# A change to a kernel

A Trainium2 kernel in raw Bass. Each change is traced through the code before it is run; then its result is given, and at the end why.

## The inputs

From the reference program:

~~~python
kernel_name = 'mk_seq_postln_d1_jaxref_r8_a45d28'
_drawn_inputs = setup_inputs
def setup_inputs(seed: int=0):
    np.random.seed(seed)
    _w = jnp.asarray
    def _L0_attn_setup():
        import jax, jax.numpy as jnp
        import numpy as np
        HEADS = 16
        DIM_HEAD = 64
        EPS = 1e-08
        key = jax.random.key(seed)
        ks = jax.random.split(key, 5)
        B, N, D = (2, 256, 128)
        inner = HEADS * DIM_HEAD
        return {'x': jax.random.normal(ks[0], (B, N, D), jnp.float32), 'Wq': jax.random.normal(ks[1], (D, inner), jnp.float32) * D ** (-0.5), 'Wkv': jax.random.normal(ks[2], (D, 2 * inner), jnp.float32) * D ** (-0.5), 'Wo': jax.random.normal(ks[3], (inner, D), jnp.float32) * inner ** (-0.5), 'bo': jax.random.normal(ks[4], (D,), jnp.float32) * 0.02}
    _L0_attn_in = _L0_attn_setup()
    def _L0_ffn_setup():
        import jax, jax.numpy as jnp
        import numpy as np
        DIM = 128
        def _reference_tuple_inner(x, W_r, W_k, W_v, mu_r, mu_k):
            B, T, C = x.shape
            x_prev = jnp.concatenate([jnp.zeros((B, 1, C), x.dtype), x[:, :-1, :]], axis=1)
            xr = mu_r * x + (1.0 - mu_r) * x_prev
            xk = mu_k * x + (1.0 - mu_k) * x_prev
            r = jax.nn.sigmoid(jnp.einsum('btc,dc->btd', xr, W_r))
            k = jnp.einsum('btc,dc->btd', xk, W_k)
            k_act = jnp.square(jax.nn.relu(k))
            out = r * jnp.einsum('btc,dc->btd', k_act, W_v)
            new_state = x[:, -1, :]
            return (out, new_state)
        key = jax.random.key(seed)
        ks = jax.random.split(key, 6)
        B, T, C = (8, 256, DIM)
        x = jax.random.normal(ks[0], (B, T, C), dtype=jnp.float32)
        s = 1.0 / np.sqrt(C)
        W_r = jax.random.uniform(ks[1], (C, C), jnp.float32, -s, s)
        W_k = jax.random.uniform(ks[2], (C, C), jnp.float32, -s, s)
        W_v = jax.random.uniform(ks[3], (C, C), jnp.float32, -s, s)
        mu_r = jax.random.uniform(ks[4], (C,), jnp.float32)
        mu_k = jax.random.uniform(ks[5], (C,), jnp.float32)
        return {'x': x, 'W_r': W_r, 'W_k': W_k, 'W_v': W_v, 'mu_r': mu_r, 'mu_k': mu_k}
    _L0_ffn_in = _L0_ffn_setup()
    _d = {'L0_attn_x': _L0_attn_in['x'], 'L0_attn_Wq': _L0_attn_in['Wq'], 'L0_attn_Wkv': _L0_attn_in['Wkv'], 'L0_attn_Wo': _L0_attn_in['Wo'], 'L0_attn_bo': _L0_attn_in['bo'], 'L0_ffn_W_r': _L0_ffn_in['W_r'], 'L0_ffn_W_k': _L0_ffn_in['W_k'], 'L0_ffn_W_v': _L0_ffn_in['W_v'], 'L0_ffn_mu_r': _L0_ffn_in['mu_r'], 'L0_ffn_mu_k': _L0_ffn_in['mu_k']}
    _x0 = _d['L0_attn_x']
    _d['L0_attn_x'] = jax.random.normal(jax.random.fold_in(jax.random.key(seed), 1), (4, 1024, 128), dtype=_x0.dtype)
    del _x0
    return _d
def setup_inputs(seed=0):
    import zlib
    import numpy as np
    out = dict(_drawn_inputs(seed))
    spreads = {}
    factors = {'L0_attn_bo': 2.765, 'L0_ffn_W_r': 3.168, 'L0_ffn_mu_r': 6.253}
    for name, (base, spread) in spreads.items():
        noise = np.random.default_rng([zlib.crc32(name.encode()), seed]).standard_normal(out[name].shape)
        drawn = base * np.exp(spread * noise) if base else spread * noise
        out[name] = jnp.asarray(drawn.astype(out[name].dtype))
    for name, factor in factors.items():
        out[name] = (out[name] * factor).astype(out[name].dtype)
    return out
~~~

## The kernel

This version passes the check below. Parts that the changes do not touch are left out, as marked.

~~~python
from contextlib import ExitStack
import concourse.bass as bass
from concourse import mybir
F32 = mybir.dt.float32
F32R = mybir.dt.float32r
ALU = mybir.AluOpType
ACT = mybir.ActivationFunctionType
P = 128
B, N, C = 4, 1024, 128
HEADS, DH = 16, 64
TILES = N // P
PAIRS = HEADS // 2
ALL_PAIRS = B * PAIRS
SLOTS = 2 * TILES
HALF = N // 2
# ... lines 16 to 54 stand in the diff
    return max(2 * b - 1, 0) if half == 0 else min(2 * b + 2, 2 * B - 1)
def at_least(eng, sem, value):
    if value <= 0:
        return
    eng.wait_ge(sem, value)
def build(nc, x, wq, wkv, wo, bo, w_r, w_k, w_v, mu_r, mu_k, out):
    r_dram = nc.dram_tensor("recips", [2, 2, N], F32).ap()
    with ExitStack() as ctx:
        def sb(name, shape, dt=F32):
            return ctx.enter_context(nc.sbuf_tensor(name, shape, dt))
        def psum(name, shape):
            return ctx.enter_context(nc.psum_tensor(name, shape, F32))
# ... lines 67 to 73 stand in the diff
        ks = sb("ks", [P, 2, 2, N], F32R)
        vs = sb("vs", [P, 2, TILES, 2, P])
        tile = sb("tile", [P, RING, N])
        neg_max = sb("neg_max", [P, RING])
        sums = sb("sums", [P, 2, 2, TILES])
        sums_eps = sb("sums_eps", [P, 2, 2, TILES])
        recips = sb("recips_sb", [P, 2, 2, TILES])
        pt0 = sb("pt0", [P, 2, 4, HALF])
        pt1 = sb("pt1", [P, 2, 8, HALF])
        ot = sb("ot", [P, N])
        rb = sb("rb", [P, N])
        y = sb("y", [P, B * N])
        x1t = sb("x1t", [P, 1 + N])
        full = [x1t[:, 1:1 + HALF], x1t[:, 1 + HALF:1 + N]]
        bo_col = sb("bo_col", [P, 1])
        small = sb("small", [P, 4])
        eps_col = sb("eps_col", [P, 1])
        ffn_t = sb("ffn_t", [P, 3, C])
        stats = sb("stats", [P, TILES, 6])
        mv = [sb(f"mv{n}", [P, TILES, 2]) for n in range(2)]
        dev = [sb(f"dev{n}", [P, TILES]) for n in range(2)]
        rstd = [sb(f"rstd{n}", [P, TILES]) for n in range(2)]
        ps_s = [psum("ps_s0", [P, N]), psum("ps_s1", [P, N])]
        ps_x = [psum(f"ps_x{n}", [P, HALF]) for n in range(NSHARED)]
# ... lines 98 to 116 stand in the diff
        s_wlo = sem("s_wlo")
        s_proj0 = sem("s_proj0")
        s_hi0 = sem("s_hi0")
        s_lo0 = sem("s_lo0")
        s_proj = sem("s_proj")
        s_full = sem("s_full")
        s_qkhi = sem("s_qkhi")
        s_qklo = sem("s_qklo")
        s_vproj = sem("s_vproj")
        s_vs = sem("s_vs")
        s_scores = sem("s_scores")
        s_evac = sem("s_evac")
        s_masked = sem("s_masked")
        s_exp = sem("s_exp")
        s_turned = [sem("s_turned0"), sem("s_turned1")]
        s_pt = [sem("s_pt0"), sem("s_pt1")]
        s_pv = sem("s_pv")
        s_ot = sem("s_ot")
        s_eps = sem("s_eps")
        s_recip = sem("s_recip")
        s_rdram = sem("s_rdram")
        s_rb = sem("s_rb")
# ... lines 139 to 144 stand in the diff
        f_dev = sem("f_dev")
        f_rstd = sem("f_rstd")
        f_x1 = sem("f_x1")
        f_x1t = sem("f_x1t")
        f_x1c = sem("f_x1c")
        f_prev = sem("f_prev")
        f_mix = sem("f_mix")
        f_k = sem("f_k")
        f_relu = sem("f_relu")
        f_act = sem("f_act")
        f_r = sem("f_r")
        f_sig = sem("f_sig")
        f_v = sem("f_v")
        f_gate = sem("f_gate")
        f_sum = sem("f_sum")
        f_fin = sem("f_fin")
        f_w = sem("f_w")
        f_wt = sem("f_wt")
        f_wc = sem("f_wc")
        f_stored = sem("f_stored")
        def tokens(cols):
            return cols.rearrange("p (t c) -> p t c", t=TILES)
        x1 = [tokens(tile[:, n, :]) for n in (0, 1)]
        gate = [tokens(tile[:, n, :]) for n in (2, 3)]
        flat0 = pt0[:, :, :, :].rearrange("p a j n -> p (a j n)")
        mix_r = [flat0[:, n * N:(n + 1) * N] for n in (0, 1)]
        mix_k = [flat0[:, n * N:(n + 1) * N] for n in (2, 3)]
        relu = [idle[:, n * N:(n + 1) * N] for n in (0, 1)]
        fin = [tokens(y[:, b * N:(b + 1) * N]) for b in range(B)]
        block = ctx.enter_context(nc.Block())
        @block.sync
        def _(sp):
# ... lines 177 to 196 stand in the diff
                sp.dma_start(r_dram[p % 2, :, :].rearrange("a (p t) -> p a t", p=P),
                             recips[:, p % 2, :, :]).then_inc(s_rdram, 16)
                sp.wait_ge(s_rdram, 16 * (p + 1))
                at_least(sp, s_norm, 2 * p)
                for a in range(2):
                    sp.dma_start(rb[a * DH:(a + 1) * DH, :], r_dram[p % 2, a, :].partition_broadcast(DH)
                                 ).then_inc(s_rb, 16)
            for b in range(B):
                sp.wait_ge(f_fin, b + 1)
                sp.dma_start(out[b, :, :].rearrange("(t p) c -> p t c", p=P), fin[b]).then_inc(f_stored, 16)
            sp.wait_ge(f_stored, 16 * B)
        @block.gpsimd
        def _(pool):
            pool.memset(ident[:, :], 0.0).then_inc(s_ident, 1)
            pool.memset(eps_col[:, :], EPS_LN).then_inc(s_ident, 1)
            pool.memset(x1t[:, 0:1], 0.0).then_inc(s_ident, 1)
            pool.wait_ge(s_ident, 3)
            pool.affine_select(out=ident[:, :], in_=ident[:, :], compare_op=ALU.not_equal, fill=1.0,
# ... lines 215 to 225 stand in the diff
            def split(p, n):
                what, c = QK[n]
                dst = qs if what == "q" else ks
                hi, lo = (dst[:, p % 2, h, c * HALF:(c + 1) * HALF] for h in (0, 1))
                done = 4 * (p - 1) + n
                at_least(pool, s_scores, SLOTS * (p - 1))
                pool.wait_ge(s_full, done + 1)
                pool.tensor_copy(hi, full[n % 2]).then_inc(s_qkhi, 1)
                pool.wait_ge(s_qkhi, done + 1)
# ... lines 235 to 241 stand in the diff
            def norm(p, c):
                cols = ot[:, c * HALF:(c + 1) * HALF].rearrange("p (t i) -> p t i", t=4)
                pool.wait_ge(s_ot, 2 * p + c + 1)
                pool.wait_ge(s_rb, 32 * (p + 1))
                pool.tensor_tensor(cols, cols, rb[:, :].rearrange("p (i t) -> p t i", t=TILES)[:, 4 * c:4 * c + 4, :],
# ... lines 247 to 284 stand in the diff
            def tokens_before(b):
                act.wait_ge(f_x1t, b + 1)
                at_least(act, f_mix, 2 * b)
                act.activation(x1t[:, 1:N + 1], ps_s[1][:, :], ACT.Copy).then_inc(f_x1c, 1)
                act.wait_ge(f_x1c, b + 1)
                at_least(act, f_r, 2 * (b - 1))
                for n, mix in enumerate((mix_r, mix_k)):
                    act.activation(mix[b % 2], x1t[:, 0:N], ACT.Copy, scale=small[:, 2 + n:3 + n]
                                   ).then_inc(f_prev, 1)
            def exp_of(p, t, a):
                slot = 2 * t + a
# ... lines 296 to 303 stand in the diff
                for n in range(FIRST_QUAD[t], FIRST_QUAD[t + 1]):
                    _, j, m = QUADS[n]
                    if n in (0, FIRST_QUAD[4]):
                        at_least(act, s_pv, 2 * (p - 1) + g + 1)
                    if p == 0 and n == FIRST_QUAD[4]:
                        act.wait_ge(s_wlo, 3)
                        act.wait_ge(f_wt, 1)
                    act.wait_ge(s_turned[0], NQ * p + n + 1)
                    act.activation(pt[:, 0, j:j + m, (t - 4 * g) * P:(t - 4 * g + 1) * P],
                                   ps_t[BANK["quad", p, 0, n]][:, 0:m, :], ACT.Copy).then_inc(s_pt[0], 1)
            def take_qk(p, n):
                done = 4 * (p - 1) + n
                act.wait_ge(s_proj, done + 1)
                at_least(act, s_qklo, done - 1)
                act.activation(full[n % 2], ps_x[BANK["qk", p, 0, n]][:, :], ACT.Copy).then_inc(s_full, 1)
            def take_v(i, n):
                act.wait_ge(s_vproj, 4 * i + n + 1)
                at_least(act, s_pv, 4 * (i - 1))
                act.activation(vs[:, i % 2, 2 * n:2 * n + 2, :, :],
                               ps_x[BANK["v", i, 0, n]][:, :].rearrange("p (t e c) -> p t e c", t=2, e=2), ACT.Copy
                               ).then_inc(s_vs, 1)
            def take_values(p, g):
                act.wait_ge(s_pv, 2 * p + g + 1)
                at_least(act, s_out, 2 * (p - 1) + g + 1)
# ... lines 328 to 351 stand in the diff
                    deviations(b, 0)
                for c in range(2):
                    act.wait_ge(f_k, 2 * (b - 1) + c + 1)
                    act.activation(relu[(b - 1) % 2][:, c * HALF:(c + 1) * HALF], ps_x[c][:, :], ACT.Relu
                                   ).then_inc(f_relu, 1)
                for c, bank in enumerate((ps_x[2], ps_o)):
                    act.wait_ge(f_r, 2 * (b - 1) + c + 1)
                    act.activation(gate[(b - 1) % 2][:, 4 * c:4 * c + 4, :],
                                   bank[:, :].rearrange("p (t c) -> p t c", t=4), ACT.Sigmoid).then_inc(f_sig, 1)
                if b < B:
                    tokens_before(b)
                deviations(b - 1, 1)
        @block.vector
# ... lines 365 to 393 stand in the diff
                    _, j, m = QUADS[n]
                    if n in (0, FIRST_QUAD[4]):
                        at_least(dve, s_pv, 2 * (p - 1) + g + 1)
                    if p == 0 and n == FIRST_QUAD[4]:
                        dve.wait_ge(s_wlo, 3)
                        dve.wait_ge(f_wt, 1)
                    dve.wait_ge(s_turned[1], NQ * p + n + 1)
                    dve.tensor_copy(pt[:, 1, j:j + m, (t - 4 * g) * P:(t - 4 * g + 1) * P],
                                    ps_t[BANK["quad", p, 1, n]][:, 0:m, :]).then_inc(s_pt[1], 1)
            def recips_of(p):
                dve.wait_ge(s_exp, SLOTS * (p + 1))
                dve.tensor_scalar(sums_eps[:, p % 2, :, :], sums[:, p % 2, :, :], EPS_SUM, None, ALU.add
                                  ).then_inc(s_eps, 1)
                at_least(dve, s_rdram, 16 * (p - 1))
                dve.wait_ge(s_eps, p + 1)
                dve.reciprocal(recips[:, p % 2, :, :], sums_eps[:, p % 2, :, :]).then_inc(s_recip, 1)
            def add_out(p, c):
                b = p // PAIRS
                cols = y[:, b * N + c * HALF:b * N + (c + 1) * HALF]
                dve.wait_ge(s_out, 2 * p + c + 1)
                dve.tensor_tensor(cols, cols, ps_x[BANK["out", p, 0, c]][:, :], ALU.add).then_inc(s_yadd, 1)
            def moments(b, half, src):
                done = TILES * norms_before(b, half)
                for t in range(TILES):
                    dve.bn_stats(stats[:, t, :], src[:, t, :]).then_inc(f_stats, 1)
                for t in range(TILES):
                    dve.wait_ge(f_stats, done + t + 1)
                    dve.bn_aggr(mv[half][:, t, :], stats[:, t, :]).then_inc(f_mv, 1)
            def normed(b, half, dst, src, done):
                n = norms_before(b, half) + 1
                dve.wait_ge(f_dev, n)
                dve.reciprocal(rstd[half][:, :], dev[half][:, :]).then_inc(f_rstd, 1)
                dve.wait_ge(f_rstd, n)
                for t in range(TILES):
                    ins = dve.tensor_scalar(dst[:, t, :], src[:, t, :], mv[half][:, t, 0:1], rstd[half][:, t:t + 1],
                                            ALU.subtract, ALU.mult)
                ins.then_inc(done, 1)
            def first_moments(b):
                dve.wait_ge(f_yt, b + 1)
                moments(b, 0, tokens(ps_s[0][:, :]))
            def mixes(b):
                for n, mix in enumerate((mix_r, mix_k)):
                    dve.wait_ge(f_prev, 2 * b + n + 1)
                    dve.scalar_tensor_tensor(out=mix[b % 2], in0=x1t[:, 1:N + 1], scalar=small[:, n:n + 1],
# ... lines 438 to 457 stand in the diff
                if b < B:
                    first_moments(b)
                for c in range(2):
                    dve.wait_ge(f_relu, 2 * (b - 1) + c + 1)
                    cols = relu[q][:, c * HALF:(c + 1) * HALF]
                    dve.scalar_tensor_tensor(out=cols, in0=ps_x[c][:, :], scalar=0.0, in1=cols,
                                             op0=ALU.max, op1=ALU.mult).then_inc(f_act, 1)
                if b < B:
                    normed(b, 0, x1[b % 2], tokens(ps_s[0][:, :]), f_x1)
                for c in range(2):
                    dve.wait_ge(f_sig, 2 * (b - 1) + c + 1)
                    dve.wait_ge(f_v, 2 * (b - 1) + c + 1)
                    part = gate[q][:, 4 * c:4 * c + 4, :]
                    dve.tensor_tensor(part, part, ps_x[c][:, :].rearrange("p (t c) -> p t c", t=4), ALU.mult
                                      ).then_inc(f_gate, 1)
                dve.wait_ge(f_gate, 2 * b)
                dve.tensor_tensor(gate[q], gate[q], x1[q], ALU.add).then_inc(f_sum, 1)
                dve.wait_ge(f_sum, b)
                moments(b - 1, 1, gate[q])
                if b < B:
                    mixes(b)
                normed(b - 1, 1, fin[b - 1], gate[q], f_fin)
        @block.tensor
        def _(pe):
            mm = nc.tensor.matmul
# ... lines 483 to 522 stand in the diff
            ins.then_inc(f_wt, 1)
            pe.wait_ge(s_lo0, 4)
            def drained(unit):
                if unit not in BANK_BEFORE:
                    return
                kind, p, a, n = BANK_BEFORE[unit]
                if kind == "quad":
                    pe.wait_ge(s_pt[a], NQ * p + n + 1)
                elif kind == "qk":
# ... lines 532 to 544 stand in the diff
                        for a in range(2):
                            rows = slice(a * DH, (a + 1) * DH)
                            ins = mm(ps_s[a][:, c * HALF:(c + 1) * HALF], qs[rows, p % 2, qh, t * P:(t + 1) * P],
# ... lines 548 to 553 stand in the diff
                    _, j, m = QUADS[n]
# ... lines 555 to 561 stand in the diff
                pt = (pt0, pt1)[g]
                final = 4 * g + 3
                if js[0] == 0:
                    for a in range(2):
                        pe.wait_ge(s_pt[a], NQ * p + FIRST_QUAD[4 * g + 4])
                    at_least(pe, s_ot, 2 * p + g)
                    if p == 0 and g == 0:
                        pe.wait_ge(f_wc, 1)
                pe.wait_ge(s_vs, 4 * (p // 2) + js[-1] // 2 + 1)
                for j in js:
                    off = max(j - 4 * g, 0) * P
                    for a in range(2):
                        ins = mm(ps_o[a * DH:(a + 1) * DH, off:HALF], vs[:, p // 2 % 2, j, p % 2, a * DH:(a + 1) * DH],
                                 pt[:, a, j, off:HALF], start=(j == 0), stop=(j == final))
                if js[-1] == final:
                    ins.then_inc(s_pv, 1)
            def project_out(p, c):
                unit = ("out", p, 0, c)
                pe.wait_ge(s_norm, 2 * p + c + 1)
                if p == 0 and c == 0:
                    pe.wait_ge(s_wo, 16)
                drained(unit)
                mm(ps_x[BANK[unit]][:, :], wos[:, p % PAIRS, :], ot[:, c * HALF:(c + 1) * HALF], start=True, stop=True
                   ).then_inc(s_out, 1)
            def turn_sums(b):
                pe.wait_ge(s_yadd, 2 * PAIRS * (b + 1))
                at_least(pe, f_x1, b)
                for t in range(TILES):
                    ins = turn(ps_s[0][:, t * P:(t + 1) * P], y[:, b * N + t * P:b * N + (t + 1) * P], ident[:, :])
                ins.then_inc(f_yt, 1)
            def turn_normed(b):
                pe.wait_ge(f_x1, b + 1)
                at_least(pe, f_x1c, b)
                for t in range(TILES):
                    ins = turn(ps_s[1][:, t * P:(t + 1) * P], x1[b % 2][:, t, :], ident[:, :])
# ... lines 597 to 621 stand in the diff
                    if t in PV_OWN and p < ALL_PAIRS:
                        values(p, 0, PV_OWN[t])
                    if p == ALL_PAIRS and t == SUMS_AT:
                        pe.wait_ge(s_evac, SLOTS * ALL_PAIRS)
                        turn_sums(0)
                    if p == ALL_PAIRS and t == MIX_AT:
                        turn_normed(0)
            for b in range(1, B + 1):
                q = (b - 1) % 2
                if b < B:
                    turn_sums(b)
                if b == 1:
                    for a in range(2):
                        pe.wait_ge(s_pt[a], NQ * ALL_PAIRS)
                    pe.wait_ge(s_yadd, 2 * ALL_PAIRS)
                    pe.wait_ge(s_ot, 2 * ALL_PAIRS)
                pe.wait_ge(f_mix, 2 * b)
                at_least(pe, f_gate, 2 * (b - 1))
                for c in range(2):
                    mm(ps_x[c][:, :], ffn_t[:, 1, :], mix_k[q][:, c * HALF:(c + 1) * HALF], start=True, stop=True
                       ).then_inc(f_k, 1)
                at_least(pe, f_sig, 2 * (b - 1))
                for c, bank in enumerate((ps_x[2], ps_o)):
                    for t in range(4):
                        ins = mm(bank[:, t * P:(t + 1) * P], mix_r[q][:, (4 * c + t) * P:(4 * c + t + 1) * P],
                                 ffn_t[:, 0, :], start=True, stop=True)
                    ins.then_inc(f_r, 1)
                for c in range(2):
                    pe.wait_ge(f_act, 2 * (b - 1) + c + 1)
                    for t in range(4):
                        ins = mm(ps_x[c][:, t * P:(t + 1) * P], relu[q][:, (4 * c + t) * P:(4 * c + t + 1) * P],
                                 ffn_t[:, 2, :], start=True, stop=True)
                    ins.then_inc(f_v, 1)
                if b < B:
# ... lines 656 to 658 left out
def kernel(**inputs):
# ... lines 660 to 664 left out
    for name in _INS:
        a = np.ascontiguousarray(inputs[name])
        arrays[f"in_{name}"] = a
        args.append(nc.dram_tensor(f"in_{name}", a.shape, mybir.dt.from_np(a.dtype), kind="ExternalInput").ap())
    out = nc.dram_tensor("out", (B, N, C), F32, kind="ExternalOutput").ap()
    build(nc, *args, out)
    return run_bass_kernel_spmd(nc, [arrays], core_ids=[0]).results[0]["out"]
~~~

## The check

Each version is built for the chip and then run in the instruction-level simulator with its race detector on. The run must end, and the outputs must be finite and agree with the reference within bounds. A version can fail by a data race, a semaphore race, a deadlock, NaN or inf, wrong values, a read of memory that it has not written, or a refusal by the build. The simulator fills memory that was never written with NaN and refuses most reads of bytes that still belong to an earlier tile.

## Change 1, to the kernel above

~~~diff
--- before.py
+++ after.py
@@ -16,39 +16,52 @@
 SCALE = DH ** -0.5
 EPS_SUM = 1e-8
 EPS_LN = 1e-5
-RING = 4
+RING = 6
+XSLOTS = 3
 MASKED = 3.0e38
 FIRST_BLOCKS = [t + 1 if t < 4 else (t + 1) // 2 for t in range(TILES)]
 QUADS = [(t, j, m) for t, h in enumerate(FIRST_BLOCKS) for j, m in ((0, h), (h, t + 1 - h)) if m]
 NQ = len(QUADS)
 FIRST_QUAD = [next(n for n, q in enumerate(QUADS) if q[0] == t) for t in range(TILES)] + [NQ]
 QK = [("q", 0), ("q", 1), ("k", 0), ("k", 1)]
-QK_AT = {0: 0, 1: 1, 2: 2, 3: 3}
-V_AT = [{4: (0, 1), 5: (2,)}, {0: (3,)}]
-OUT_AT = {6: 0, 7: 1}
-PV_BEFORE = {1: (0, 1), 2: (2, 3), 3: (4, 5), 4: (6, 7)}
-PV_OWN = {5: (0,), 6: (1,), 7: (2, 3)}
-NORM_AT = {4: 0, 5: 1}
+QK_AT = {0: (0, 1), 1: (2,), 3: (3,)}
+SPLIT_AT = {0: 0, 1: 1, 3: 2, 4: 3}
+V_AT = 1
+X_AT = 1
+OUT_AT = {3: 0, 5: 1}
+TURN_AT = {0: ((1, 7),), 1: ((0, 0),), 3: ((0, 1), (0, 2)), 5: ((0, 3), (0, 4)), 7: ((0, 5), (0, 6))}
+PV_BEFORE = {2: (0, 1, 2), 4: (3, 4, 5, 6, 7)}
+PV_OWN = {6: (0, 1, 2, 3)}
 SUMS_AT = 1
-MIX_AT = 3
-def step_before(p, t):
-    return (p, t - 1) if t else (p - 1, TILES - 1)
+MIX_AT = 4
+def turned_in(p, t):
+    return [(p - back, u) for back, u in TURN_AT.get(t, ()) if 0 <= p - back < ALL_PAIRS]
+def x_half(p):
+    b, r = p // PAIRS + 1, p % PAIRS
+    return [(b, r - 1)] if b < B and r in (1, 2) else []
+def slot_of(p, t, a):
+    return 2 * ((TILES * p + t) % (RING // 2)) + a
 NSHARED = 3
 UNITS = []
 for _p in range(ALL_PAIRS + 1):
     for _t in range(TILES):
-        _q, _u = step_before(_p, _t)
-        _live, _turned = _p < ALL_PAIRS, 0 <= _q < ALL_PAIRS
-        if _turned:
-            UNITS += [("quad", _q, 0, n) for n in range(FIRST_QUAD[_u], FIRST_QUAD[_u + 1])]
-        if _t in QK_AT and _p + 1 < ALL_PAIRS:
-            UNITS.append(("qk", _p + 1, 0, QK_AT[_t]))
-        if _live:
-            UNITS += [("v", _p // 2, 0, n) for n in V_AT[_p % 2].get(_t, ())]
+        _first = [("qk", _p + 1, 0, n) for n in QK_AT.get(_t, ()) if _p + 1 < ALL_PAIRS]
+        _quads = [[("quad", q, a, n) for q, u in turned_in(_p, _t) for n in range(FIRST_QUAD[u], FIRST_QUAD[u + 1])]
+                  for a in range(2)]
+        if _t == 0:
+            UNITS += _first + _quads[0] + _quads[1]
+            continue
+        UNITS += _quads[0]
+        if _t == V_AT and _p < ALL_PAIRS:
+            UNITS.append(("v", _p // 2, 0, 2 * (_p % 2)))
+        UNITS += _first
+        if _t == V_AT and _p < ALL_PAIRS:
+            UNITS.append(("v", _p // 2, 0, 2 * (_p % 2) + 1))
+        if _t == X_AT and _p < ALL_PAIRS:
+            UNITS += [("x", b, 0, c) for b, c in x_half(_p)]
         if _t in OUT_AT and _p > 0:
             UNITS.append(("out", _p - 1, 0, OUT_AT[_t]))
-        if _turned:
-            UNITS += [("quad", _q, 1, n) for n in range(FIRST_QUAD[_u], FIRST_QUAD[_u + 1])]
+        UNITS += _quads[1]
 BANK = {unit: at % NSHARED for at, unit in enumerate(UNITS)}
 BANK_BEFORE = {unit: UNITS[at - NSHARED] for at, unit in enumerate(UNITS) if at >= NSHARED}
 def norms_before(b, half):
@@ -67,7 +80,7 @@
         def sem(name):
             return ctx.enter_context(nc.semaphore(name))
         ident = sb("ident", [P, P])
-        xs = sb("xs", [P, B, 2, N], F32R)
+        xs = sb("xs", [P, XSLOTS, 2, N], F32R)
         ws = sb("ws", [P, 3, 2, N], F32R)
         wos = sb("wos", [P, PAIRS, C])
         qs = sb("qs", [P, 2, 2, N], F32R)
@@ -98,19 +111,20 @@
         ps_t = [bank[:, :].rearrange("p (b i) -> p b i", b=4) for bank in ps_x]
         ps_o = psum("ps_o", [P, HALF])
         idle = pt1[:, :, :, :].rearrange("p a j n -> p (a j n)")
-        x_raw = [idle[:, b * N:(b + 1) * N] for b in range(B)]
+        x_raw = [idle[:, 0:N]] + [y[:, b * N:(b + 1) * N] for b in range(1, B)]
         w_raw = [idle[:, (B + n) * N:(B + n + 1) * N] for n in range(3)]
         w_ffn = idle[:, 7 * N:7 * N + 3 * C].rearrange("p (w c) -> p w c", w=3)
         s_ident = sem("s_ident")
-        s_x0raw = sem("s_x0raw")
-        s_xraw = sem("s_xraw")
+        s_xraw = [sem(f"s_xraw{b}") for b in range(B)]
         s_w0raw = sem("s_w0raw")
         s_wraw = sem("s_wraw")
+        s_bo = sem("s_bo")
         s_small = sem("s_small")
         s_wo = sem("s_wo")
         s_xturned = sem("s_xturned")
         s_xhi = sem("s_xhi")
         s_xlo = sem("s_xlo")
+        s_xy = sem("s_xy")
         s_w0hi = sem("s_w0hi")
         s_w0lo = sem("s_w0lo")
         s_whi = sem("s_whi")
@@ -139,6 +153,7 @@
         s_norm = sem("s_norm")
         s_out = sem("s_out")
         s_yadd = sem("s_yadd")
+        f_mu = sem("f_mu")
         f_yt = sem("f_yt")
         f_stats = sem("f_stats")
         f_mv = sem("f_mv")
@@ -177,20 +192,17 @@
             def load_tokens(b, done):
                 sp.dma_start(x_raw[b].rearrange("p (t c) -> p t c", t=TILES),
                              x[b, :, :].rearrange("(t p) c -> p t c", p=P)).then_inc(done, 16)
-            load_tokens(0, s_x0raw)
-            sp.dma_start(w_raw[0][:, 0:P], wq[:, 0:P]).then_inc(s_w0raw, 16)
-            sp.dma_start(w_raw[1][:, 0:P], wkv[:, 0:P]).then_inc(s_w0raw, 16)
-            sp.dma_start(w_raw[0][:, P:N], wq[:, P:N]).then_inc(s_wraw, 16)
-            sp.dma_start(w_raw[1][:, P:N], wkv[:, P:N]).then_inc(s_wraw, 16)
+            load_tokens(0, s_xraw[0])
             sp.dma_start(w_raw[2], wkv[:, N:2 * N]).then_inc(s_wraw, 16)
-            sp.dma_start(bo_col[:, :], bo.rearrange("(p a) -> p a", a=1)).then_inc(s_small, 16)
+            sp.dma_start(w_raw[0][:, 2 * P:N], wq[:, 2 * P:N]).then_inc(s_wraw, 16)
+            sp.dma_start(w_raw[1][:, 2 * P:N], wkv[:, 2 * P:N]).then_inc(s_wraw, 16)
+            for n, w in enumerate((w_r, w_k, w_v)):
+                sp.dma_start(w_ffn[:, n, :], w).then_inc(f_w, 16)
             for b in range(1, B):
-                load_tokens(b, s_xraw)
+                load_tokens(b, s_xraw[b])
+            sp.dma_start(wos[:, :, :], wo.rearrange("(a p) c -> p a c", p=P)).then_inc(s_wo, 16)
             sp.dma_start(small[:, 0:1], mu_r.rearrange("(p a) -> p a", a=1)).then_inc(s_small, 16)
             sp.dma_start(small[:, 1:2], mu_k.rearrange("(p a) -> p a", a=1)).then_inc(s_small, 16)
-            for n, w in enumerate((w_r, w_k, w_v)):
-                sp.dma_start(w_ffn[:, n, :], w).then_inc(f_w, 16)
-            sp.dma_start(wos[:, :, :], wo.rearrange("(a p) c -> p a c", p=P)).then_inc(s_wo, 16)
             for p in range(ALL_PAIRS):
                 sp.wait_ge(s_recip, p + 1)
                 at_least(sp, s_rb, 32 * (p - 1))
@@ -215,11 +227,9 @@
                                base=0, pattern=[[-1, P]], channel_multiplier=1).then_inc(s_ident, 1)
             fill = pool.to_reg(MASKED)
             pool.wait_ge(s_wraw, 48)
-            for w in (2, 0, 1):
-                first = 0 if w == 2 else P
+            for n, w in enumerate((2, 0, 1)):
+                first = 0 if w == 2 else 2 * P
                 pool.tensor_copy(ws[:, w, 0, first:N], w_raw[w][:, first:N]).then_inc(s_whi, 1)
-            for n, w in enumerate((2, 0, 1)):
-                first = 0 if w == 2 else P
                 pool.wait_ge(s_whi, n + 1)
                 pool.tensor_tensor(ws[:, w, 1, first:N], w_raw[w][:, first:N], ws[:, w, 0, first:N].bitcast(F32),
                                    ALU.subtract).then_inc(s_wlo, 1)
@@ -235,7 +245,7 @@
                 pool.tensor_tensor(lo, full[n % 2], hi.bitcast(F32), ALU.subtract).then_inc(s_qklo, 1)
             def mask(p, t, a):
                 slot = 2 * t + a
-                block_of = tile[:, slot % RING, t * P:(t + 1) * P]
+                block_of = tile[:, slot_of(p, t, a), t * P:(t + 1) * P]
                 pool.wait_ge(s_evac, SLOTS * p + slot + 1)
                 pool.affine_select(out=block_of, in_=block_of, compare_op=ALU.is_ge, fill=fill, base=0,
                                    pattern=[[-1, P]], channel_multiplier=1).then_inc(s_masked, 1)
@@ -247,38 +257,42 @@
                                    ALU.mult).then_inc(s_norm, 1)
             for p in range(ALL_PAIRS + 1):
                 for t in range(TILES):
+                    if t == 5 and p > 0:
+                        norm(p - 1, 1)
                     if p < ALL_PAIRS:
                         mask(p, t, 0)
                         mask(p, t, 1)
-                    if t in QK_AT and p + 1 < ALL_PAIRS:
-                        split(p + 1, QK_AT[t])
-                    if t in NORM_AT and p > 0:
-                        norm(p - 1, NORM_AT[t])
+                    if t == 2 and p > 0:
+                        norm(p - 1, 0)
+                    if t in SPLIT_AT and p + 1 < ALL_PAIRS:
+                        split(p + 1, SPLIT_AT[t])
         @block.scalar
         def _(act):
-            def high_of_tokens(b):
-                act.wait_ge(s_xturned, b + 1)
-                act.activation(xs[:, b, 0, :], ps_s[b % 2][:, :], ACT.Copy).then_inc(s_xhi, 1)
-            def tokens_with_bias(b):
-                act.activation(y[:, b * N:(b + 1) * N], ps_s[b % 2][:, :], ACT.Identity,
-                               bias=bo_col[:, 0:1]).then_inc(s_xhi, 1)
+            act.dma_start(w_raw[0][:, 0:2 * P], wq[:, 0:2 * P]).then_inc(s_w0raw, 16)
+            act.dma_start(w_raw[1][:, 0:2 * P], wkv[:, 0:2 * P]).then_inc(s_w0raw, 16)
+            act.dma_start(bo_col[:, :], bo.rearrange("(p a) -> p a", a=1)).then_inc(s_bo, 16)
             act.wait_ge(s_w0raw, 32)
             for w in range(2):
-                act.activation(ws[:, w, 0, 0:P], w_raw[w][:, 0:P], ACT.Copy).then_inc(s_w0hi, 1)
-            high_of_tokens(0)
+                act.activation(ws[:, w, 0, 0:2 * P], w_raw[w][:, 0:2 * P], ACT.Copy).then_inc(s_w0hi, 1)
+            act.wait_ge(s_xturned, 1)
+            act.activation(xs[:, 0, 0, :], ps_s[0][:, :], ACT.Copy).then_inc(s_xhi, 1)
+            act.wait_ge(s_bo, 16)
+            act.activation(y[:, 0:N], ps_s[0][:, :], ACT.Identity, bias=bo_col[:, 0:1]).then_inc(s_xy, 1)
             for n, (what, c) in enumerate(QK):
                 dst = qs if what == "q" else ks
                 act.wait_ge(s_proj0, n + 1)
                 act.activation(dst[:, 0, 0, c * HALF:(c + 1) * HALF], ps_x[n % NSHARED][:, :], ACT.Copy
                                ).then_inc(s_hi0, 1)
-            act.wait_ge(s_small, 48)
-            tokens_with_bias(0)
-            for b in range(1, B):
-                high_of_tokens(b)
-                tokens_with_bias(b)
             act.wait_ge(f_wt, 1)
             act.activation(ffn_t[:, :, :], ps_o[:, 0:3 * C].rearrange("p (w c) -> p w c", w=3), ACT.Copy
                            ).then_inc(f_wc, 1)
+            def take_x(b, c):
+                turned = ps_x[BANK["x", b, 0, c]]
+                act.wait_ge(s_xturned, 2 * b + c)
+                act.activation(xs[:, b % XSLOTS, 0, c * HALF:(c + 1) * HALF], turned[:, :], ACT.Copy
+                               ).then_inc(s_xhi, 1)
+                act.activation(y[:, b * N + c * HALF:b * N + (c + 1) * HALF], turned[:, :], ACT.Identity,
+                               bias=bo_col[:, 0:1]).then_inc(s_xy, 1)
             def deviations(b, half):
                 act.wait_ge(f_mv, TILES * norms_before(b, half) + TILES)
                 act.activation(dev[half][:, :], mv[half][:, :, 1], ACT.Sqrt, bias=eps_col[:, 0:1]).then_inc(f_dev, 1)
@@ -296,8 +310,9 @@
                 if t == 0 and a == 0:
                     at_least(act, s_eps, p - 1)
                 act.wait_ge(s_masked, SLOTS * p + slot + 1)
-                cols = tile[:, slot % RING, 0:(t + 1) * P]
-                act.activation(cols, cols, ACT.Exp, bias=neg_max[:, slot % RING:slot % RING + 1], scale=-1.0,
+                at = slot_of(p, t, a)
+                cols = tile[:, at, 0:(t + 1) * P]
+                act.activation(cols, cols, ACT.Exp, bias=neg_max[:, at:at + 1], scale=-1.0,
                                accum_out=sums[:, p % 2, a, t:t + 1]).then_inc(s_exp, 1)
             def take_turned(p, t):
                 pt, g = (pt0, 0) if t < 4 else (pt1, 1)
@@ -328,24 +343,34 @@
                 act.activation(ot[:, g * HALF:(g + 1) * HALF], ps_o[:, :], ACT.Copy).then_inc(s_ot, 1)
             for p in range(ALL_PAIRS + 1):
                 for t in range(TILES):
-                    q, u = step_before(p, t)
-                    if t == 0 and p > 0:
-                        take_values(p - 1, 0)
                     if t == 5 and p > 0:
                         take_values(p - 1, 1)
-                    if 0 <= q < ALL_PAIRS:
+                    if t == 7 and p < ALL_PAIRS:
+                        take_values(p, 0)
+                    if t == 0 and p + 1 < ALL_PAIRS:
+                        take_qk(p + 1, 0)
+                        take_qk(p + 1, 1)
+                    for q, u in turned_in(p, t):
                         take_turned(q, u)
-                    if t in QK_AT and p + 1 < ALL_PAIRS:
-                        take_qk(p + 1, QK_AT[t])
+                    if t == V_AT and p < ALL_PAIRS:
+                        take_v(p // 2, 2 * (p % 2))
+                    if t == 1 and p + 1 < ALL_PAIRS:
+                        take_qk(p + 1, 2)
+                    if t == V_AT and p < ALL_PAIRS:
+                        take_v(p // 2, 2 * (p % 2) + 1)
+                    if t == X_AT and p < ALL_PAIRS:
+                        for b, c in x_half(p):
+                            take_x(b, c)
+                    if t == 3 and p + 1 < ALL_PAIRS:
+                        take_qk(p + 1, 3)
                     if p < ALL_PAIRS:
-                        for n in V_AT[p % 2].get(t, ()):
-                            take_v(p // 2, n)
                         exp_of(p, t, 0)
                         exp_of(p, t, 1)
                     if p == ALL_PAIRS and t == SUMS_AT:
                         deviations(0, 0)
                     if p == ALL_PAIRS and t == MIX_AT:
                         act.wait_ge(s_qklo, 4 * (ALL_PAIRS - 1))
+                        act.wait_ge(f_mu, 1)
                         tokens_before(0)
             for b in range(1, B + 1):
                 if b < B:
@@ -365,29 +390,28 @@
         def _(dve):
             for w in range(2):
                 dve.wait_ge(s_w0hi, w + 1)
-                dve.tensor_tensor(ws[:, w, 1, 0:P], w_raw[w][:, 0:P], ws[:, w, 0, 0:P].bitcast(F32), ALU.subtract
-                                  ).then_inc(s_w0lo, 1)
-            def low_of_tokens(b):
-                dve.wait_ge(s_xhi, 1 if b == 0 else 2 * b + 2)
-                dve.tensor_tensor(xs[:, b, 1, :], ps_s[b % 2][:, :], xs[:, b, 0, :].bitcast(F32), ALU.subtract
-                                  ).then_inc(s_xlo, 1)
-            low_of_tokens(0)
+                dve.tensor_tensor(ws[:, w, 1, 0:2 * P], w_raw[w][:, 0:2 * P], ws[:, w, 0, 0:2 * P].bitcast(F32),
+                                  ALU.subtract).then_inc(s_w0lo, 1)
+            dve.wait_ge(s_xhi, 1)
+            dve.tensor_tensor(xs[:, 0, 1, :], ps_s[0][:, :], xs[:, 0, 0, :].bitcast(F32), ALU.subtract
+                              ).then_inc(s_xlo, 1)
             for n, (what, c) in enumerate(QK):
                 dst = qs if what == "q" else ks
                 hi, lo = (dst[:, 0, h, c * HALF:(c + 1) * HALF] for h in (0, 1))
                 dve.wait_ge(s_hi0, n + 1)
                 dve.tensor_tensor(lo, ps_x[n % NSHARED][:, :], hi.bitcast(F32), ALU.subtract).then_inc(s_lo0, 1)
-            for b in range(1, B):
-                low_of_tokens(b)
-            dve.wait_ge(s_small, 48)
-            dve.tensor_scalar(small[:, 2:4], small[:, 0:2], -1.0, 1.0, ALU.mult, ALU.add)
+            def low_of_tokens(b, c):
+                cols = slice(c * HALF, (c + 1) * HALF)
+                dve.wait_ge(s_xhi, 2 * b + c)
+                dve.tensor_tensor(xs[:, b % XSLOTS, 1, cols], ps_x[BANK["x", b, 0, c]][:, :],
+                                  xs[:, b % XSLOTS, 0, cols].bitcast(F32), ALU.subtract).then_inc(s_xlo, 1)
             def evacuate(p, t, a):
-                slot = 2 * t + a
-                q, u = (p, t - 2) if t >= 2 else (p - 1, t + TILES - 2)
+                q, u = (p, t - 3) if t >= 3 else (p - 1, t + TILES - 3)
                 at_least(dve, s_turned[a], NQ * q + FIRST_QUAD[u + 1])
-                dve.wait_ge(s_scores, SLOTS * p + slot + 1)
-                dve.tensor_scalar(tile[:, slot % RING, :], ps_s[a][:, :], -SCALE, None, ALU.mult, ALU.min,
-                                  accum_out=neg_max[:, slot % RING:slot % RING + 1]).then_inc(s_evac, 1)
+                dve.wait_ge(s_scores, SLOTS * p + 2 * t + a + 1)
+                at = slot_of(p, t, a)
+                dve.tensor_scalar(tile[:, at, :], ps_s[a][:, :], -SCALE, None, ALU.mult, ALU.min,
+                                  accum_out=neg_max[:, at:at + 1]).then_inc(s_evac, 1)
             def take_turned(p, t):
                 pt, g = (pt0, 0) if t < 4 else (pt1, 1)
                 for n in range(FIRST_QUAD[t], FIRST_QUAD[t + 1]):
@@ -438,20 +462,25 @@
                                              in1=mix[b % 2], op0=ALU.mult, op1=ALU.add).then_inc(f_mix, 1)
             for p in range(ALL_PAIRS + 1):
                 for t in range(TILES):
-                    q, u = step_before(p, t)
                     if p < ALL_PAIRS:
                         evacuate(p, t, 0)
                         evacuate(p, t, 1)
-                    if t == 1 and p > 0:
+                    if t == 0 and p > 0:
                         recips_of(p - 1)
+                    if t == X_AT and p < ALL_PAIRS:
+                        for b, c in x_half(p):
+                            low_of_tokens(b, c)
                     if t in OUT_AT and p > 0:
                         add_out(p - 1, OUT_AT[t])
-                    if 0 <= q < ALL_PAIRS:
+                    for q, u in turned_in(p, t):
                         take_turned(q, u)
                     if p == ALL_PAIRS and t == SUMS_AT:
                         first_moments(0)
                         normed(0, 0, x1[0], tokens(ps_s[0][:, :]), f_x1)
                     if p == ALL_PAIRS and t == MIX_AT:
+                        dve.wait_ge(s_small, 32)
+                        dve.tensor_scalar(small[:, 2:4], small[:, 0:2], -1.0, 1.0, ALU.mult, ALU.add
+                                          ).then_inc(f_mu, 1)
                         mixes(0)
             for b in range(1, B + 1):
                 q = (b - 1) % 2
@@ -483,40 +512,35 @@
             turn = nc.tensor.transpose
             terms = ((0, 0), (1, 0), (0, 1))
             pe.wait_ge(s_ident, 4)
-            def turn_tokens(b):
-                for t in range(TILES):
-                    ins = turn(ps_s[b % 2][:, t * P:(t + 1) * P], x_raw[b][:, t * P:(t + 1) * P], ident[:, :])
-                ins.then_inc(s_xturned, 1)
             def project_qk(p, n, bank, done):
                 b, r = divmod(p, PAIRS)
                 what, c = QK[n]
                 for m, (wh, xh) in enumerate(terms):
                     ins = mm(bank[:, :], ws[:, "qk".index(what), wh, r * P:(r + 1) * P],
-                             xs[:, b, xh, c * HALF:(c + 1) * HALF], start=(m == 0), stop=(m == 2))
+                             xs[:, b % XSLOTS, xh, c * HALF:(c + 1) * HALF], start=(m == 0), stop=(m == 2))
                 ins.then_inc(done, 1)
             def project_v(i, n, bank):
                 b, r = divmod(2 * i, PAIRS)
                 for t in range(2):
                     at = slice((2 * n + t) * P, (2 * n + t + 1) * P)
                     for m, (wh, xh) in enumerate(terms):
-                        ins = mm(bank[:, 2 * t * P:2 * (t + 1) * P], xs[:, b, xh, at],
+                        ins = mm(bank[:, 2 * t * P:2 * (t + 1) * P], xs[:, b % XSLOTS, xh, at],
                                  ws[:, 2, wh, r * P:(r + 2) * P], start=(m == 0), stop=(m == 2))
                 ins.then_inc(s_vproj, 1)
-            pe.wait_ge(s_x0raw, 16)
-            turn_tokens(0)
+            def turn_x(b, c, bank):
+                for t in range(4):
+                    ins = turn(bank[:, t * P:(t + 1) * P], x_raw[b][:, (4 * c + t) * P:(4 * c + t + 1) * P], ident[:, :])
+                ins.then_inc(s_xturned, 1)
+            pe.wait_ge(s_xraw[0], 16)
+            for t in range(TILES):
+                ins = turn(ps_s[0][:, t * P:(t + 1) * P], x_raw[0][:, t * P:(t + 1) * P], ident[:, :])
+            ins.then_inc(s_xturned, 1)
             pe.wait_ge(s_w0lo, 2)
             pe.wait_ge(s_xlo, 1)
             for n in range(4):
                 if n >= NSHARED:
                     pe.wait_ge(s_lo0, n - NSHARED + 1)
                 project_qk(0, n, ps_x[n % NSHARED], s_proj0)
-            pe.wait_ge(s_xraw, 16 * (B - 1))
-            for b in range(1, B):
-                if b == 2:
-                    pe.wait_ge(s_xhi, 2)
-                if b == 3:
-                    pe.wait_ge(s_xlo, 2)
-                turn_tokens(b)
             pe.wait_ge(f_w, 48)
             for n in range(3):
                 ins = turn(ps_o[:, n * C:(n + 1) * C], w_ffn[:, n, :], ident[:, :])
@@ -532,13 +556,16 @@
                     pe.wait_ge(s_full, 4 * (p - 1) + n + 1)
                 elif kind == "v":
                     pe.wait_ge(s_vs, 4 * p + n + 1)
+                elif kind == "x":
+                    pe.wait_ge(s_xy, 2 * p + n)
+                    pe.wait_ge(s_xlo, 2 * p + n)
                 else:
                     pe.wait_ge(s_yadd, 2 * p + n + 1)
             def scores(p, t):
                 if t == 0 and p > 0:
                     pe.wait_ge(s_qklo, 4 * p)
                 if p == 0 and t == 0:
-                    pe.wait_ge(s_xlo, B)
+                    pe.wait_ge(s_xy, 1)
                 at_least(pe, s_evac, SLOTS * p + 2 * t)
                 for c in range(2):
                     for m, (kh, qh) in enumerate(terms):
@@ -548,6 +575,24 @@
                                      ks[rows, p % 2, kh, c * HALF:(c + 1) * HALF], start=(m == 0), stop=(m == 2))
                             if c == 1 and m == 2:
                                 ins.then_inc(s_scores, 1)
+            def qk_of(p, t):
+                if p >= ALL_PAIRS:
+                    return
+                b, r = divmod(p, PAIRS)
+                for n in QK_AT.get(t, ()):
+                    unit = ("qk", p, 0, n)
+                    if p == 2 and n == 0:
+                        pe.wait_ge(s_wlo, 3)
+                    if r == 0 and n == 0:
+                        pe.wait_ge(s_xlo, 2 * b + 1)
+                    drained(unit)
+                    project_qk(p, n, ps_x[BANK[unit]], s_proj)
+            def v_of(p, n):
+                unit = ("v", p // 2, 0, 2 * (p % 2) + n)
+                if p == 0 and n == 0:
+                    pe.wait_ge(s_wlo, 1)
+                drained(unit)
+                project_v(p // 2, 2 * (p % 2) + n, ps_x[BANK[unit]])
             def turn_tile(p, t, a):
                 pe.wait_ge(s_exp, SLOTS * p + 2 * t + a + 1)
                 for n in range(FIRST_QUAD[t], FIRST_QUAD[t + 1]):
@@ -555,7 +600,7 @@
                     unit = ("quad", p, a, n)
                     drained(unit)
                     for b in range(m):
-                        ins = turn(ps_t[BANK[unit]][:, b, :], tile[:, (2 * t + a) % RING, (j + b) * P:(j + b + 1) * P],
+                        ins = turn(ps_t[BANK[unit]][:, b, :], tile[:, slot_of(p, t, a), (j + b) * P:(j + b + 1) * P],
                                    ident[:, :])
                     ins.then_inc(s_turned[a], 1)
             def values(p, g, js):
@@ -597,25 +642,27 @@
                 ins.then_inc(f_x1t, 1)
             for p in range(ALL_PAIRS + 1):
                 for t in range(TILES):
-                    q, u = step_before(p, t)
                     if p < ALL_PAIRS:
                         scores(p, t)
-                    if 0 <= q < ALL_PAIRS:
+                    if t == 0:
+                        qk_of(p + 1, t)
+                    for q, u in turned_in(p, t):
                         turn_tile(q, u, 0)
-                    if t in QK_AT and p + 1 < ALL_PAIRS:
-                        unit = ("qk", p + 1, 0, QK_AT[t])
-                        if p == 0 and t == 0:
-                            pe.wait_ge(s_wlo, 3)
-                        drained(unit)
-                        project_qk(p + 1, QK_AT[t], ps_x[BANK[unit]], s_proj)
-                    if p < ALL_PAIRS:
-                        for n in V_AT[p % 2].get(t, ()):
-                            unit = ("v", p // 2, 0, n)
+                    if t == V_AT and p < ALL_PAIRS:
+                        v_of(p, 0)
+                    if t > 0:
+                        qk_of(p + 1, t)
+                    if t == V_AT and p < ALL_PAIRS:
+                        v_of(p, 1)
+                    if t == X_AT and p < ALL_PAIRS:
+                        for b, c in x_half(p):
+                            unit = ("x", b, 0, c)
                             drained(unit)
-                            project_v(p // 2, n, ps_x[BANK[unit]])
+                            pe.wait_ge(s_xraw[b], 16)
+                            turn_x(b, c, ps_x[BANK[unit]])
                     if t in OUT_AT and p > 0:
                         project_out(p - 1, OUT_AT[t])
-                    if 0 <= q < ALL_PAIRS:
+                    for q, u in turned_in(p, t):
                         turn_tile(q, u, 1)
                     if t in PV_BEFORE and p > 0:
                         values(p - 1, 1, PV_BEFORE[t])
~~~

### Trace

1. Hunks in order.
 - Constants: `RING` 4→6, `XSLOTS = 3`, new step tables, `slot_of`, a new `UNITS` order over the three `ps_x` banks.
 - `xs` has 3 slots; `x_raw[1..3]` move into `y`. New semaphores: `s_xraw[b]`, `s_bo`, `s_xy`, `f_mu`.
 - SP loads reordered; three loads move to ACT. The first 256 weight columns go to ACT/DVE, the rest to Pool.
 - Pool: `norm` and `split` move.
 - ACT: `take_x`, `slot_of`, new loop order.
 - DVE: `low_of_tokens(b, c)`, evacuation distance 3, late `small`.
 - PE: `turn_x`, `qk_of`, `v_of`, new loop order.

2. Space. `tile` gains 2·4096 B, `xs` loses 8192 B, `neg_max` gains 8 B. Large tensors: xs, ws, tile 24576 each; qs, ks, vs, pt0, y 16384 each; pt1 32768; wos, ot, rb 4096 each; x1t 4100; ffn_t 1536; ident 512; small ones about 880. The sum is about 207,732 B against about 212,800. It fits. PSUM is unchanged: 4+3+1 banks.

3. Weights. ACT waits `s_w0raw` 32 for two loads, and DVE makes the low parts of columns 0:256. Pairs 0 and 1 need columns 0:256, covered by `pe.wait_ge(s_w0lo, 2)`. Pair 2 needs 256:384: `if p == 2 and n == 0: pe.wait_ge(s_wlo, 3)`. Pool finishes w=2 first, so `s_wlo` 1 covers V at p=0. `s_wraw` 48 equals its three loads. Closed.

4. x counts. Batch 0 gives `s_xturned`, `s_xhi`, `s_xlo` and `s_xy` one each. `x_half` gives p=1:(1,0), 2:(1,1), 9:(2,0), 10:(2,1), 17:(3,0), 18:(3,1). Half (1,0) makes each count 2 = 2b+c; (3,1) makes 7. Pair 8's projection, issued at p=7, waits `s_xlo` 3; pair 16 waits 5; pair 24 waits 7. All agree.

5. Does batch 3 overwrite live `xs`? It uses slot 0 at p=17. Batch 0's last reader is V of p=7, earlier on PE than the turn that signals `s_xturned` 6. The Trainium skill says matmuls complete in program order, so ACT's wait covers it; DVE follows through `s_xhi`.

6. Does `take_x` overwrite untransposed tokens in `y`? `turn_x` reads columns (4c..4c+3)·128, exactly the half that ACT rewrites after `act.wait_ge(s_xturned, 2 * b + c)`. The other half is untouched. DVE's later `add_out` waits `s_out`, after PE waited `s_xy` in `drained`. For `y[0]`, PE waits `s_xy` 1 in `scores(0, 0)`. Closed.

7. Two readers of one PSUM bank. ACT copies `ps_s[0]` and signals `s_xhi`, then reads it again for `y`; DVE waits `s_xhi` 1 and reads `ps_s[0]` too. Nothing orders those two reads. The same holds in `take_x` and `low_of_tokens(b, c)`, where DVE waits only the count of the first ACT read. Previously the waits `2 * b + 2`, and the `s_xlo`→`s_proj0` chain for batch 0, separated them. The Trainium skill states that ScalarE and VectorE reads of one bank and quadrant collide on silicon. In values, both only read, and both finish before PE rewrites: `scores(0,0)` waits `s_xy` with `s_xlo` already held, and `drained` waits both. So no byte is in dispute; whether the simulator reports a read beside a read is not settled by any line. This stays an open risk.

8. Ring. `slot_of` uses (8p+t)%3; `evacuate` waits for tile t−3. Turns: tile 0 at step 1, 1–2 at 3, 3–4 at 5, 5–6 at 7, 7 at next step 0. Evacuation 4 needs tile 1 (step 3), 6 needs 3 (step 5), 7 needs 4 (step 5), next 0 needs 5 (step 7), next 2 needs 7 (next step 0). PE has always issued that turn before the scores that need the evacuation. At p=0, tiles 0..2 give thresholds ≤ 0. No cycle.

9. Bank rotation. PE step 0: qk 0,1, quads a=0, quads a=1. Step 1: quad, v, qk 2, v, x, quad. Steps 3 and 5: quads, then qk (at 3), out, quads. `UNITS` follows it exactly, and ACT takes in the same order. DVE takes x low, out, then a=1 quads, also PE's order. `drained("x")` covers both readers.

10. QK buffers. `take_qk` n=2 at step 1 needs `split` 0, done by Pool at step 0; n=3 at step 3 needs `split` 1, done at step 1. Split 3 is at step 4, before the next pair's `s_qklo` wait. Closed.

11. Values. PV_OWN at 6 needs quads 0..3 (tile 3 turned at 5) and V 0,1. Group 1 of an even pair needs V 3, made at step 1 of the next pair, before steps 2 and 4. `take_values(p,0)` at 7 and `(p-1,1)` at 5 keep `s_ot` counts 2p+1, 2p+2. Pool's `norm` at 2 and 5 feeds out at 3 and 5. At step 5 ACT takes values first, Pool normalises before masks, PE then projects: no cycle. `recips_of` at step 0 waits exps already issued in step 7.

12. pt1 over raw weights. Tile 4 is written at step 5 after `s_wlo` 3 and `f_wt` 1; DVE already met `s_w0hi` 2, and `x_raw[0]` was turned before ACT's `s_xturned` 1. Covered.

13. Tail. Slot of (31,7) is 255%3=0, so `x1[0]` and `x1[1]` reuse its slots. Both turns are issued at PE step 0 of p=32, before `turn_sums` and `f_yt`, which DVE waits. `small[:, 2:4]` is written after `s_small` 32 and read by ACT after `f_mu` 1. At step 4 ACT waits `f_x1t`, issued by PE in that step; DVE's `mixes` follow. ACT takes the last values at step 5 and the rest drains.

14. New operands: fp32 PSUM reads by ACT and DVE, one PSUM input in the low subtraction, 512-column outputs. Legal.

15. Weighing: ordering, counts, ring and values close. The riskiest new access is the paired ACT/DVE read of one bank in step 7; its reuse is closed by the `s_xy` and `s_xlo` waits, though a bank check that counts reads against reads would report it. A pass is the likelier outcome.

Verdict before the run: it passes the check (chance of passing: 70 in 100).

### Result

The version failed with a data race.

~~~text
PsumBankConflict: PSUM bank conflict (core 0): DVE READ(ps_s0) and the earlier Activation READ(ps_s0) both use PSUM bank 0, partitions 0-31, and nothing orders them: the earlier instruction is Activation instruction #7 and engine DVE is only synchronized with Activation instructions through #6.
Prior Instruction I-2159 : ACT Activation wait:S[s_bo]>=16 out=[dt.float32@y_set:[[4096, 128], [1, 1024]]] in=[dt.float32@ps_s0_set:[[1024, 128], [1, 1024]], dt.float32@bo_col_set:[[1, 128], [1, 1]], 1, 0] func=ActivationFunctionType.Identity  update:S[s_xy]++1
Current Instruction I-4900 : DVE TensorTensor wait:S[s_xhi]>=1 out=[dt.float32r@xs_set+1024:[[6144, 128], [1, 1024]]] in=[dt.float32@ps_s0_set:[[1024, 128], [1, 1024]], dt.float32@xs_set:[[6144, 128], [1, 1024]]] op=AluOpType.subtract  update:S[s_xlo]++1
~~~

## Trying a fix

Step 7 found it: Activation #7, the `s_xy` copy of `ps_s0`, lies outside the `s_xhi` 1 wait, which reaches only #6. `low_of_tokens(b, c)` has the same slip. Each DVE read needs a wait on the second read's `s_xy` count.

~~~diff
--- before.py
+++ after.py
@@ -394,4 +394,5 @@
                                   ALU.subtract).then_inc(s_w0lo, 1)
             dve.wait_ge(s_xhi, 1)
+            dve.wait_ge(s_xy, 1)
             dve.tensor_tensor(xs[:, 0, 1, :], ps_s[0][:, :], xs[:, 0, 0, :].bitcast(F32), ALU.subtract
                               ).then_inc(s_xlo, 1)
@@ -404,4 +405,5 @@
                 cols = slice(c * HALF, (c + 1) * HALF)
                 dve.wait_ge(s_xhi, 2 * b + c)
+                dve.wait_ge(s_xy, 2 * b + c)
                 dve.tensor_tensor(xs[:, b % XSLOTS, 1, cols], ps_x[BANK["x", b, 0, c]][:, :],
                                   xs[:, b % XSLOTS, 0, cols].bitcast(F32), ALU.subtract).then_inc(s_xlo, 1)
~~~

`s_xy` rises once for batch 0 and once per half afterwards, so 1 and `2 * b + c` count exactly the second ACT read of each bank. ACT reaches those reads without any DVE low part: batch 0 needs only the token turn and `s_bo`, so no cycle forms. No memory or count changes. The main risk is another ordering fault that the early stop hid, in the new bank rotation, the ring or the left-out lines; a pass is still likelier. Chance of passing: 77 in 100.

The patched version passed the check.

The message names only the pair on `ps_s0`, and the run bears out that ordering the second ACT reads before the DVE reads cures the fault. That `low_of_tokens(b, c)` has the same fault follows from the code; the two added waits were not tried apart. It gives up batch 0's overlap of the low part with `s_bo` and the bias copy; ordering that copy after `s_xlo` 1 would also do. "without any DVE low part" fails for `take_x`: ACT's `s_proj0` waits need `s_xlo` 1. "only the token turn" omits `s_w0raw` 32.

## Why change 1 failed

The deciding rule comes from the Trainium skill's PSUM page: a ScalarE read and a VectorE read of one bank and quadrant must not overlap. That page measured an error and mostly wrong data for the colliding readers, so a run on a chip could give wrong values too. Before the change, `tokens_with_bias(0)` came behind a DVE low part already done, and later batches' waits counted the bias read.

The trace in hindsight. Step 7 found the exact pair and then misjudged it. It said "both only read" and "no byte is in dispute", and called the simulator's view unsettled. The PSUM page includes reads against reads, and colliding readers mostly get wrong data there, so the bytes delivered to `y` and to the low half of `xs` were in dispute. Comparing `dve.wait_ge(s_xhi, 1)` with the second activation, which signals `s_xy`, already gave the verdict.

Steps 6 and 9 tested only the reuse of the bytes and the bank; `drained("x")` orders PE's rewrite after both readers but does not order the readers against each other. Step 15 rightly said that the `s_xy` and `s_xlo` waits close the reuse, and it named the bank check as open, but it still held a pass the likelier outcome although no wait ordered the two reads. The space sum of step 2 holds on recount, and the patched version passed with the weights, ring and bank rotation of steps 3, 8 and 9 unchanged.

To carry over. When ACT and DVE both access one PSUM bank and quadrant, check that each access of one engine is ordered against each access of the other, reads against reads included, because on trn2 two such accesses conflict when they overlap in time. A wait that counts only the first of two ACT reads does not order the second. Waits before the bank's reuse do not supply that order.
